# A change to a kernel

A Trainium2 kernel in raw Bass. Each change is traced through the code before it is run; then its result is given, and at the end why.

## The inputs

From the reference program:

~~~python
kernel_name = 'mk_hybrid_d2_jaxref_r8_736aa7'
~~~

The reference program's inputs, by name, type and shape:

~~~text
L0_attn_a_x: float32 [8, 256, 128]
L0_attn_a_W_q: float32 [64, 128]
L0_attn_a_W_k: float32 [64, 128]
L0_attn_a_W_v: float32 [1024, 128]
L0_attn_a_W_nudge: float32 [16, 4, 4]
L0_attn_a_chamber_bonus: float32 [16, 16]
L0_attn_a_W_out: float32 [128, 1024]
L0_attn_a_simple_roots: float32 [4, 4]
L0_attn_b_Wq: float32 [128, 1024]
L0_attn_b_Wk: float32 [128, 512]
L0_attn_b_Wv: float32 [128, 512]
L0_attn_b_Wo: float32 [1024, 128]
L0_ffn_W1: float32 [8, 128, 512]
L0_ffn_b1: float32 [8, 512]
L0_ffn_W2: float32 [8, 512, 128]
L0_ffn_b2: float32 [8, 128]
L0_ffn_Wr: float32 [128, 8]
L0_ffn_br: float32 [8]
L1_attn_a_b: float32 [256, 256]
L1_attn_a_Wqkv: float32 [128, 384]
L1_attn_a_bqkv: float32 [384]
L1_attn_a_Wout: float32 [128, 128]
L1_attn_a_bout: float32 [128]
L1_attn_b_ln_w: float32 [128]
L1_attn_b_ln_b: float32 [128]
L1_attn_b_Wq: float32 [128, 128]
L1_attn_b_Wk: float32 [128, 128]
L1_attn_b_Wv: float32 [128, 256]
L1_attn_b_conv_q: float32 [128, 4]
L1_attn_b_conv_k: float32 [128, 4]
L1_attn_b_conv_v: float32 [256, 4]
L1_attn_b_Wb: float32 [128, 4]
L1_attn_b_Wa: float32 [128, 4]
L1_attn_b_A_log: float32 [4]
L1_attn_b_dt_bias: float32 [4]
L1_attn_b_Wg: float32 [128, 256]
L1_attn_b_norm_w: float32 [64]
L1_attn_b_Wo: float32 [256, 128]
L1_ffn_w_gate: float32 [352, 128]
L1_ffn_w_up: float32 [352, 128]
L1_ffn_w_down: float32 [128, 352]
~~~

## The kernel

This version passes the check below. Parts that the changes do not touch are left out, as marked.

~~~python
from contextlib import ExitStack
import numpy as np
import concourse.bass as bass
from concourse import mybir
from concourse.alu_op_type import AluOpType as ALU
F32 = mybir.dt.float32
BF16 = mybir.dt.bfloat16
I32 = mybir.dt.int32
U32 = mybir.dt.uint32
ACT = mybir.ActivationFunctionType
AX = mybir.AxisListType.X
P = 128
D = 128
B, T = 8, 256
NT = B * T // P
TB = T // P
EPS = 1e-5
STAGES = list(range(8))
# ... lines 19 to 28 stand in the diff
    def sb(self, name, shape, dt=F32):
        return self.ctx.enter_context(self.nc.sbuf_tensor(f"{self.name}_{name}", shape, dt))
    def ps(self, name, shape, dt=F32):
        return self.ctx.enter_context(self.nc.psum_tensor(f"{self.name}_{name}", shape, dt))
    def sem(self, name):
        if not self.sems:
            self.ctx.callback(self.clear)
        self.sems.append(self.nc.alloc_semaphore(name=f"{self.name}_{name}"))
        return self.sems[-1]
# ... lines 38 to 43 stand in the diff
        made = s.sem("made")
        block = ctx.enter_context(nc.Block())
        @block.sync
        def _(sp):
            sp.dma_start(g.x[:], dram["x"].rearrange("(n p) d -> p n d", p=P)).then_inc(g.x_loaded, 16)
            for name, tile, src in g.loads:
                if name not in g.groups:
                    continue
                sp.dma_start(tile, src).then_inc(g.loaded[name], 16)
        @block.gpsimd
        def _(pool):
            nc.gpsimd.memset(g.ident[:], 0.0).then_inc(made, 1)
            nc.gpsimd.memset(g.ones[:], 1.0).then_inc(made, 1)
            nc.gpsimd.memset(g.neg_half[:], -0.5).then_inc(made, 1)
            pool.wait_ge(made, 3)
            nc.gpsimd.affine_select(out=g.ident[:], in_=g.ident[:], compare_op=ALU.not_equal, fill=1.0,
                                    base=0, pattern=[[-1, P]], channel_multiplier=1).then_inc(made, 1)
            nc.gpsimd.affine_select(out=g.strict[:], in_=g.ones[:], compare_op=ALU.is_gt, fill=0.0,
                                    base=0, pattern=[[1, P]], channel_multiplier=-1).then_inc(made, 1)
            nc.gpsimd.memset(g.mask_b[:], -1.0e30).then_inc(made, 1)
            pool.wait_ge(made, 6)
            nc.gpsimd.affine_select(out=g.mask_b[:], in_=g.mask_b[:], compare_op=ALU.is_gt, fill=0.0,
                                    base=0, pattern=[[1, P]], channel_multiplier=-1).then_inc(made, 1)
            nc.gpsimd.tensor_copy(g.ident_b[:], g.ident[:]).then_inc(made, 1)
            nc.gpsimd.iota(g.iota_i[:, 0:32], pattern=[[1, 32]], base=0, channel_multiplier=0).then_inc(made, 1)
            pool.wait_ge(made, 9)
        @block.vector
        def _(dve):
            dve.wait_ge(made, 9)
            nc.vector.tensor_copy(g.iota[:], g.iota_i[:, 0:32]).then_inc(made, 1)
def norm_block(nc, g, name, src, dst, dstT, gain=None, shift=None):
    GROUP = 4
    with ExitStack() as ctx:
# ... lines 77 to 82 left out
        chain, var_ready, rstd_ready, normed, turned, stored = map(
            s.sem, ("chain", "var_ready", "rstd_ready", "normed", "turned", "stored"))
        block = ctx.enter_context(nc.Block())
        @block.vector
        def _(dve):
            dve.wait_ge(g.x_loaded, 16)
            for n in range(NT):
                nc.vector.bn_stats(stats[:, n, :], src[:, n, :]).then_inc(chain, 1)
            dve.wait_ge(chain, NT)
            for n in range(NT):
                nc.vector.bn_aggr(moments[:, n, :], stats[:, n, :]).then_inc(chain, 1)
            dve.wait_ge(chain, 2 * NT)
            nc.vector.tensor_scalar(var_eps[:], moments[:, :, 1], EPS, None, ALU.add).then_inc(var_ready, 1)
            dve.wait_ge(rstd_ready, 1)
            for n in range(NT):
                nc.vector.tensor_scalar(dst[:, n, :], src[:, n, :], moments[:, n, 0:1], rstd[:, n:n + 1],
                                        ALU.subtract, ALU.mult).then_inc(normed, 1)
        @block.gpsimd
        def _(pool):
            pool.wait_ge(var_ready, 1)
            nc.gpsimd.tensor_tensor(rstd[:], var_eps[:], g.neg_half[:, 0:NT], ALU.pow).then_inc(rstd_ready, 1)
        if dstT is not None:
            @block.tensor
            def _(pe):
                for n in range(NT):
                    pe.wait_ge(normed, n + 1)
                    nc.tensor.transpose(tp[:, n // GROUP, n % GROUP * P:n % GROUP * P + P], dst[:, n, :],
                                        g.ident[:]).then_inc(turned, 1)
            @block.scalar
            def _(act):
                if gain is not None:
                    act.wait_ge(g.loaded["L1b"], 16 * g.n_loads["L1b"])
                for c in range(NT // GROUP):
                    act.wait_ge(turned, GROUP * (c + 1))
                    nc.scalar.activation(dstT[:, c * GROUP * P:(c + 1) * GROUP * P], tp[:, c, :], ACT.Identity,
                                         scale=1.0 if gain is None else gain,
                                         bias=0.0 if shift is None else shift).then_inc(stored, 1)
                act.wait_ge(stored, NT // GROUP)
E_, F_ = 8, 512
NS = NT + E_ - 1
FC = F_ // P
def route_block(nc, g, r):
    with ExitStack() as ctx:
# ... lines 126 to 152 left out
        chain, logits_ready, centred, exps_ready, onehot_ready, counts_ready = map(
            s.sem, ("chain", "logits_ready", "centred", "exps_ready", "onehot_ready", "counts_ready"))
        block = ctx.enter_context(nc.Block())
        @block.tensor
        def _(pe):
            pe.wait_ge(g.loaded["moe"], 16 * g.n_loads["moe"])
            for n in range(NT):
                ins = nc.tensor.matmul(lg[:, n, :], lhsT=g.xnT[:, n * P:(n + 1) * P], rhs=g.Wr[:],
                                       start=True, stop=True)
            ins.then_inc(logits_ready, 1)
            pe.wait_ge(onehot_ready, 1)
            nc.tensor.matmul(pre[:], lhsT=g.strict[:], rhs=oh[:], start=True, stop=True)
            nc.tensor.matmul(tot[:], lhsT=g.ones[:], rhs=oh[:], start=True, stop=True).then_inc(counts_ready, 1)
        @block.scalar
        def _(act):
            act.wait_ge(centred, 1)
            nc.scalar.activation(ex[:], first[:], ACT.Exp).then_inc(exps_ready, 1)
        @block.vector
        def _(dve):
# ... lines 172 to 179 left out
            nc.vector.tensor_tensor(first[:], L[:], mxb, ALU.subtract).then_inc(centred, 1)
# ... lines 181 to 210 left out
def experts_block(nc, g, r):
    with ExitStack() as ctx:
# ... lines 213 to 222 left out
        ps_t = s.ps("ps_t", [P, 2, F_])
        ps_y = s.ps("ps_y", [P, 2, F_])
        (scattered, sorted_in, x_turned, xT_ready, h_ready, hb_ready, gelu_ready, h_turned, hT_ready,
         y_ready, y_biased, y_out, gathered, zeroed) = map(s.sem, (
             "scattered", "sorted_in", "x_turned", "xT_ready", "h_ready", "hb_ready", "gelu_ready", "h_turned",
             "hT_ready", "y_ready", "y_biased", "y_out", "gathered", "zeroed"))
        block = ctx.enter_context(nc.Block())
        QUARTER = 6
        parts = [(a, min(a + QUARTER, NS)) for a in range(0, NS, QUARTER)]
        @block.gpsimd
        def _(pool):
            if r.tag == "0":
                nc.gpsimd.memset(xs[:], 0.0).then_inc(zeroed, 1)
                pool.wait_ge(zeroed, 1)
                pool.dma_start(g.sorted_x.rearrange("(n p) d -> p n d", p=P), xs[:]).then_inc(scattered, 16)
                pool.wait_ge(scattered, 16)
            z = 16 if r.tag == "0" else 0
            for n in range(NT):
                pool.indirect_dma_start(out=g.sorted_x, out_offset=bass.IndirectOffsetOnAxis(ap=r.slot[:, n:n + 1], axis=0),
                                        in_=g.xn[:, n, :], in_offset=None).then_inc(scattered, 16)
            pool.wait_ge(y_out, 16 * NS)
            for n in range(NT):
                pool.indirect_dma_start(out=yg[:, n, :], out_offset=None, in_=g.sorted_y,
                                        in_offset=bass.IndirectOffsetOnAxis(ap=r.slot[:, n:n + 1], axis=0)
                                        ).then_inc(gathered, 16)
        @block.sync
        def _(sp):
            z = 16 if r.tag == "0" else 0
            sp.wait_ge(scattered, 16 * NT + z)
            for k, (a, c) in enumerate(parts):
                sp.dma_start(xs[:, a:c, :], g.sorted_x.rearrange("(n p) d -> p n d", p=P)[:, a:c, :]).then_inc(sorted_in, 16)
            for j in range(NS):
                sp.wait_ge(y_biased, j + 1)
                sp.dma_start(g.sorted_y[j * P:(j + 1) * P, :], ys[:, j, :]).then_inc(y_out, 16)
        @block.tensor
        def _(pe):
            def up(j):
                pe.wait_ge(sorted_in, 16 * len(parts))
                if j >= 1:
                    pe.wait_ge(xT_ready, j)
                nc.tensor.transpose(ps_x[:, 0, 0:P], xs[:, j, :], g.ident[:]).then_inc(x_turned, 1)
# ... lines 264 to 292 left out
        def _(act):
            for j in range(NS):
                act.wait_ge(hb_ready, j + 1)
                if j >= 2:
                    act.wait_ge(h_turned, j - 1)
                nc.scalar.activation(h[:, j % 2, :], hb[:, j % 2, :], ACT.Gelu).then_inc(gelu_ready, 1)
                act.wait_ge(h_turned, j + 1)
                if j >= 2:
                    act.wait_ge(y_ready, j - 1)
                nc.scalar.activation(hT[:, j % 2, :, :].rearrange("p c k -> p (c k)"), ps_t[:, j % 2, :], ACT.Copy).then_inc(hT_ready, 1)
# ... lines 303 to 342 left out
H_, DH, DV = 16, 4, 64
GR = 4
HG = H_ // GR
def chamber_prepare_block(nc, g, a):
    HD = H_ * DH
    with ExitStack() as ctx:
# ... lines 349 to 355 stand in the diff
        lerp = s.sb("lerp", [P, NT * H_, 8])
        dif = s.sb("dif", [P, NT * H_, 4])
        bT = s.sb("bT", [P, T])
        mT = s.sb("mT", [P, T])
        pq = s.ps("pq", [P, 4, 512])
        pt = s.ps("pt", [P, 4, 512])
        (chain, qk_ready, squared, n2_ready, rn_ready, qkn_ready, turned, qkT_ready, nudged, sigmoid_ready,
         bonus_ready, bonus_turned, max_ready, max_turned, done) = map(s.sem, (
             "chain", "qk_ready", "squared", "n2_ready", "rn_ready", "qkn_ready", "turned", "qkT_ready", "nudged",
             "sigmoid_ready", "bonus_ready", "bonus_turned", "max_ready", "max_turned", "done"))
        block = ctx.enter_context(nc.Block())
        bank = lambda n: (n // 4, slice(n % 4 * P, n % 4 * P + P))
        pqv = pq[:].rearrange("p a (b c) -> p (a b) c", c=P)
        @block.tensor
        def _(pe):
# ... lines 371 to 376 left out
            for n in range(NT):
                c, sl = bank(n)
                nc.tensor.transpose(pt[:, c, sl], a.qk[:, n, :], g.ident[:]).then_inc(turned, 1)
# ... lines 380 to 385 left out
            for j in range(TB):
                ins = nc.tensor.transpose(pt[:, 0, j * P:(j + 1) * P],
                                          a.bonus[:, j].rearrange("p b h -> p (b h)"), g.ident[:])
            ins.then_inc(bonus_turned, 1)
            pe.wait_ge(max_ready, 1)
            for j in range(TB):
                ins = nc.tensor.transpose(pt[:, 1, j * P:(j + 1) * P], mT[:, j * P:(j + 1) * P], g.ident[:])
            ins.then_inc(max_turned, 1)
        @block.scalar
# ... lines 395 to 412 stand in the diff
            dve.wait_ge(g.loaded["L0a"], 16 * g.n_loads["L0a"])
            cb = g.cb[:].rearrange("p (h c) -> p h c", h=H_)
            link(nc.vector.tensor_tensor(cbd[:], cb[:, :, 8:16], cb[:, :, 0:8], ALU.subtract))
            dve.wait_ge(squared, 1)
# ... lines 417 to 422 stand in the diff
            dve.wait_ge(squared, 2)
# ... lines 424 to 429 stand in the diff
                                         pqv[:, :, 0:HD].rearrange("p n (h d) -> p n h d", d=DH),
                                         norm2[:, 0:NT * H_].rearrange("p (n h) -> p n h", n=NT).unsqueeze(3).to_broadcast([P, NT, H_, DH]),
                                         ALU.mult))
            sgv = sig[:].rearrange("p (n h) r -> p n h r", n=NT)
            lv = lerp[:].rearrange("p (n h) c -> p n h c", n=NT)
# ... lines 435 to 445 stand in the diff
                link(nc.vector.tensor_tensor(dif[:, :, 0:w], dif[:, :, 0:w], sig[:, :, rbit:rbit + 1].to_broadcast([P, NT * H_, w]), ALU.mult))
                if rbit:
                    link(nc.vector.tensor_tensor(lerp[:, :, 0:w], lerp[:, :, 0:w], dif[:, :, 0:w], ALU.add))
            by_tile = lambda m: m[:, :, 0].rearrange("p (b j h) -> p b j h", b=B, j=TB)
            nc.vector.tensor_tensor(a.bonus[:].rearrange("p j b h -> p b j h"), by_tile(lerp), by_tile(dif), ALU.add).then_inc(bonus_ready, 1)
            dve.wait_ge(bonus_turned, 1)
            link(nc.vector.tensor_copy(bT[:], pt[:, 0, 0:T]))
            nc.vector.tensor_tensor_scan(mT[:], bT[:], bT[:], -3.0e38, ALU.max, ALU.max).then_inc(max_ready, 1)
# ... lines 454 to 465 stand in the diff
        o = s.sb("o", [P, 2, TB, H_ * DV])
        oT = s.sb("oT", [P, 8, T])
        ps_s = s.ps("ps_s", [P, SR, 512])
        o_banks = s.ps("ps_o", [P, 2, 512])
        ps_o = [o_banks[:, k, 0:TB * 2 * (DV + 1)].rearrange("p (j h v) -> p j h v", j=TB, h=2) for k in range(2)]
        ps_t = s.ps("ps_t", [P, 2, 512])
# ... lines 472 to 480 stand in the diff
        NV = TB * 2
        NO = TB * 2
        @block.gpsimd
        def _(pool):
# ... lines 485 to 501 stand in the diff
                for h in range(H_):
                    i = b * H_ + h
                    pool.wait_ge(expd, i + 1)
                    diag = pr[:, i % SR, :].rearrange("p (a c) -> p a c", c=P)[:, 0:3:2, :]
                    nc.gpsimd.affine_select(out=diag, in_=diag, compare_op=ALU.is_ge, fill=0.0, base=0,
                                            pattern=[[0, 2], [1, P]], channel_multiplier=-1).then_inc(masked, 1)
                if b + 2 < B:
                    widen(b + 2)
# ... lines 510 to 516 stand in the diff
                        if i % NW >= 2:
                            pe.wait_ge(w_stored, i - 1)
                        elif b >= 1:
                            pe.wait_ge(w_stored, NW * b)
# ... lines 521 to 528 stand in the diff
                        i = NV * b + 2 * j + c
                        if i:
                            pe.wait_ge(v_stored, i)
                        if b >= 2 and c == 0 and j == 0:
                            pe.wait_ge(added, TB * (b - 1))
# ... lines 534 to 536 left out
            def scores(b, h):
                i = b * H_ + h
                if h == 0:
                    pe.wait_ge(w_stored, NW * (b + 1))
                if i >= SR:
                    pe.wait_ge(expd, i - SR + 1)
                t, r = h // GR, slice(h % GR * 32, h % GR * 32 + 32)
                kT, qT = wideT[r, b % 2, 1, t, :], wideT[r, b % 2, 0, t, :]
                nc.tensor.matmul(ps_s[:, i % SR, 0:T], lhsT=kT[:, 0:P], rhs=qT[:, 0:T], start=True, stop=True)
                nc.tensor.matmul(ps_s[:, i % SR, T:T + P], lhsT=kT[:, P:T], rhs=qT[:, P:T], start=True, stop=True).then_inc(scored, 1)
            def values(b, h):
                i = b * H_ + h
                if h == 0:
                    pe.wait_ge(v_stored, NV * (b + 1))
                    pe.wait_ge(kept, 1)
                pe.wait_ge(masked, i + 1)
                k = i // 2
                if k >= 2 and h % 2 == 0:
                    pe.wait_ge(o_ready, k - 1)
# ... lines 556 to 560 left out
            def project(b):
                pe.wait_ge(o_ready, PAIRS * (b + 1))
                for j in range(TB):
                    for c in range(2):
                        i = NO * b + 2 * j + c
                        if i % 2 == 0:
                            pe.wait_ge(w_stored, NW * min(b + 2, B))
                        if i >= 2 and i % 4 >= 2:
                            pe.wait_ge(o_stored, i - 1)
                        for q in range(4):
                            ins = nc.tensor.transpose(ps_t[:, i % 2, q * P:(q + 1) * P],
                                                      o[:, b % 2, j, (4 * c + q) * P:(4 * c + q + 1) * P], g.ident[:])
                        ins.then_inc(o_turned, 1)
                for j in range(TB):
                    pe.wait_ge(o_stored, NO * b + 2 * j + 2)
                    pe.wait_ge(v_stored, NV * min(b + 2, B))
                    if b or j:
                        pe.wait_ge(added, TB * b + j)
# ... lines 579 to 581 left out
                    ins.then_inc(proj, 1)
            prepare(0)
            for b in range(B):
# ... lines 585 to 589 left out
                if b + 1 < B:
# ... lines 591 to 593 left out
        def _(act):
            def prepare(b):
                for i in range(NW * b, NW * b + NW):
                    act.wait_ge(w_turned, i + 1)
                    qk, j = divmod(i % NW, TB)
                    if b >= 2 and i % NW == 0:
                        act.wait_ge(scored, H_ * (b - 1))
                    nc.scalar.activation(wideT[:, b % 2, qk, :, j * P:(j + 1) * P], ps_t[:, i % 2, :].rearrange("p (t c) -> p t c", t=HG),
# ... lines 602 to 610 left out
            for b in range(B):
# ... lines 612 to 617 left out
                if b + 1 < B:
                    prepare(b + 1)
                for i in range(NO * b, NO * b + NO):
                    j, c = divmod(i % NO, 2)
                    act.wait_ge(o_turned, i + 1)
                    if b and i % NO == 0:
                        act.wait_ge(proj, TB * b)
                    nc.scalar.activation(oT[:, 4 * c:4 * c + 4, j * P:(j + 1) * P],
                                         ps_t[:, i % 2, :].rearrange("p (q c) -> p q c", q=4), ACT.Copy).then_inc(o_stored, 1)
# ... lines 627 to 633 stand in the diff
                    if b >= 2 and pair == 0:
                        dve.wait_ge(o_turned, NO * (b - 1))
                    link(nc.vector.reciprocal(rden[:, k % 2], ps_o[k % 2][:, :, :, DV]))
                    nc.vector.tensor_tensor(o[:, b % 2, :, pair * 2 * DV:(pair + 1) * 2 * DV].rearrange("p j (h v) -> p j h v", v=DV),
                                            ps_o[k % 2][:, :, :, 0:DV], rden[:, k % 2].unsqueeze(3).to_broadcast([P, TB, 2, DV]),
                                            ALU.mult).then_inc(o_ready, 1)
                for j in range(TB):
                    dve.wait_ge(proj, TB * b + j + 1)
                    n = b * TB + j
                    nc.vector.tensor_tensor(g.x[:, n, :], ps_v[:, 0:D], g.x[:, n, :], ALU.add).then_inc(added, 1)
def chamber_attention(nc, g):
    with ExitStack() as ctx:
        s = Scope(nc, ctx, "ch")
        norm_block(nc, g, "chln", g.x, g.xn, g.xnT)
        a = type("Chamber", (), {})()
# ... lines 649 to 654 stand in the diff
    with ExitStack() as ctx:
        s = Scope(nc, ctx, "at" + tag)
        NQK = heads + kv_heads
        BK = (NQK + 1) // 2
# ... lines 659 to 679 left out
        (qk_made, rotated, qk_ready, v_made, v_ready, scored, maxed, expd, inverted, scaled, p_turned,
         pT_ready, summed, oT_ready, proj, added, chain) = map(s.sem, (
             "qk_made", "rotated", "qk_ready", "v_made", "v_ready", "scored", "maxed", "expd", "inverted", "scaled",
             "p_turned", "pT_ready", "summed", "oT_ready", "proj", "added", "chain"))
        block = ctx.enter_context(nc.Block())
        N = B * heads
        ahead = lambda b: b + 1
        span = lambda j: slice(0, C0) if j == 0 else slice(C0, SW)
        @block.tensor
        def _(pe):
            pe.wait_ge(g.loaded[w.group], 16 * g.n_loads[w.group])
            def prepare(b):
                for c in range(BK):
# ... lines 693 to 695 left out
                    for u in range(2 * c, min(2 * c + 2, NQK)):
                        ins = nc.tensor.matmul(ps_q[:, u % 2 * T:(u % 2 + 1) * T], lhsT=w.qk[:, u * D:(u + 1) * D],
                                               rhs=g.xnT[:, b * T:(b + 1) * T], start=True, stop=True)
                    ins.then_inc(qk_made, 1)
                for j in range(TB):
# ... lines 701 to 703 left out
                    if b >= NBUF and j == 0:
                        pe.wait_ge(added, TB * (b - NBUF + 1))
                    nc.tensor.matmul(ps_v[:, 0:VW], lhsT=g.xnT[:, n * P:(n + 1) * P], rhs=w.v, start=True, stop=True).then_inc(v_made, 1)
            def scores(i):
# ... lines 708 to 713 left out
                for j in range(TB):
                    out = ps_s[:, i % 2, span(j)]
                    ins = nc.tensor.matmul(out, lhsT=qkT[:, b % NBUF, h, j * P:(j + 1) * P],
                                           rhs=qkT[:, b % NBUF, k, 0:out.shape[1]], start=True, stop=not causal)
                    if causal:
                        ins = nc.tensor.matmul(ps_s[:, i % 2, span(j).stop - P:span(j).stop], lhsT=g.ident_b[:], rhs=g.mask_b[:],
                                               start=False, stop=True)
                ins.then_inc(scored, 1)
            def turn(i):
# ... lines 723 to 725 left out
                for m, (j, k) in enumerate(blocks):
# ... lines 727 to 742 left out
            def project(b):
                pe.wait_ge(oT_ready, heads * (b + 1))
                pe.wait_ge(v_ready, TB * min(b + NBUF, B))
                for j in range(TB):
                    if b or j:
                        pe.wait_ge(added, TB * b + j)
# ... lines 749 to 751 left out
                    ins.then_inc(proj, 1)
# ... lines 753 to 804 left out
        def _(dve):
            dve.wait_ge(g.loaded[w.group], 16 * g.n_loads[w.group])
            link = Chain(dve, chain)
            def prepare(b):
                for c in range(BK):
# ... lines 810 to 812 left out
                    src = ps_q[:, 0:u * T].rearrange("p (u t) -> p u t", u=u)
                    if w.rope:
# ... lines 815 to 817 left out
                        half = P // 2
# ... lines 819 to 821 left out
                        nc.vector.tensor_tensor(dst[1][half:P], src[0:half], sin[0:half], ALU.mult).then_inc(rotated, 1)
# ... lines 823 to 839 left out
            for i in range(N + 3):
                if i < N:
# ... lines 842 to 852 left out
                    nc.vector.reciprocal(inv[:, i % 2, :], total[:, i % 2, :]).then_inc(inverted, 1)
                if 2 <= i < N + 2:
# ... lines 855 to 857 left out
                    if b >= 2 and h == 0:
                        dve.wait_ge(proj, TB * (b - 1))
                    nc.vector.tensor_copy(oT[:, b % 2, h, :], ps_o[:, k % 2, 0:T]).then_inc(oT_ready, 1)
                    if h == heads - 1:
                        for j in range(TB):
                            n = b * TB + j
                            dve.wait_ge(proj, n + 1)
                            if w.o_bias is not None:
                                link(nc.vector.tensor_tensor(g.x[:, n, :], g.x[:, n, :], w.o_bias, ALU.add))
                            nc.vector.tensor_tensor(g.x[:, n, :], ps_v[:, 0:D], g.x[:, n, :], ALU.add).then_inc(added, 1)
# ... lines 868 to 877 left out
    dve_link(nc.vector.tensor_reduce(amax, src, AX, ALU.max, apply_absolute_value=True))
# ... lines 879 to 881 left out
def quantise_round(dve_link, nc, src, inv, unit, magic):
    shape = list(src.shape)
# ... lines 884 to 888 left out
def ffn_weights_block(nc, g):
    W = 6 * P + IP
    with ExitStack() as ctx:
# ... lines 892 to 899 left out
        cleared, loaded, chain, quantised, turned = map(s.sem, ("cleared", "loaded", "chain", "quantised", "turned"))
        block = ctx.enter_context(nc.Block())
        LAST = I_ - 2 * P
        @block.gpsimd
        def _(pool):
            nc.gpsimd.memset(raw[:], 0.0).then_inc(cleared, 1)
        @block.sync
        def _(sp):
            sp.wait_ge(cleared, 1)
            for m, src in enumerate((g.dram["L1_ffn_w_gate"], g.dram["L1_ffn_w_up"])):
                dst = raw[:, m * 3 * P:(m + 1) * 3 * P].rearrange("p (c k) -> p c k", c=3)
                sp.dma_start(dst[:, 0:2, :], src[0:2 * P, :].rearrange("(c p) k -> p c k", p=P)).then_inc(loaded, 16)
                sp.dma_start(dst[0:LAST, 2, :], src[2 * P:I_, :]).then_inc(loaded, 16)
            sp.dma_start(raw[:, 6 * P:6 * P + I_], g.dram["L1_ffn_w_down"]).then_inc(loaded, 16)
        @block.vector
        def _(dve):
            link = Chain(dve, chain)
            dve.wait_ge(loaded, 5 * 16)
            b3 = lambda m: m[:].rearrange("p (b q) -> p b q", q=QB)
            quantise_scales(link, nc, b3(raw), amax[:], scale[:], inv[:])
            link(quantise_round(link, nc, b3(raw), inv[:], b3(unit), b3(magic)))
            nc.vector.tensor_tensor(b3(unit), b3(unit), scale[:].unsqueeze(2).to_broadcast([P, W // QB, QB]),
                                    ALU.mult).then_inc(quantised, 1)
        @block.tensor
        def _(pe):
            pe.wait_ge(quantised, 1)
            for m in range(3):
                for c in range(3):
                    ins = nc.tensor.transpose(tp[:, m, c * P:(c + 1) * P], unit[:, (3 * m + c) * P:(3 * m + c + 1) * P], g.ident[:])
                ins.then_inc(turned, 1)
        @block.scalar
        def _(act):
            act.wait_ge(turned, 3)
            for m in range(2):
                nc.scalar.activation(g.wguT[:, m * I_:(m + 1) * I_], tp[:, m, 0:I_], ACT.Copy)
            nc.scalar.activation(g.wdT[:].rearrange("p c n -> p (c n)"), tp[:, 2, 0:IP], ACT.Copy)
def ffn_block(nc, g, tag):
    with ExitStack() as ctx:
# ... lines 938 to 959 left out
        ps_t = s.ps("ps_t", [P, 2, 512])
        ps_y = s.ps("ps_y", [P, 512])
        (chain, xq_ready, x_turned, x_stored, gated, silu_ready, rounded, hq_ready, h_turned, h_stored, down, added,
         padded) = map(s.sem, ("chain", "xq_ready", "x_turned", "x_stored", "gated", "silu_ready", "rounded", "hq_ready",
                               "h_turned", "h_stored", "down", "added", "padded"))
        block = ctx.enter_context(nc.Block())
        hb = lambda m: m.rearrange("p (b q) -> p b q", q=QB)
        @block.gpsimd
        def _(pool):
            nc.gpsimd.memset(h[:], 0.0).then_inc(padded, 1)
            for n in range(NT):
                pool.wait_ge(rounded, n + 1)
                if n >= 2:
                    pool.wait_ge(h_turned, n - 1)
                nc.gpsimd.tensor_tensor(hb(hq[:, n % 2, :]), hb(hunit[:, n % 2, :]),
                                        hscale[:, n % 2, :].unsqueeze(2).to_broadcast([P, HB, QB]), ALU.mult).then_inc(hq_ready, 1)
        @block.tensor
        def _(pe):
            def up(n):
# ... lines 979 to 981 left out
                nc.tensor.transpose(ps_x[:, 0:P], unit[:, n, :], g.ident[:]).then_inc(x_turned, 1)
# ... lines 983 to 994 left out
            def project(n):
                pe.wait_ge(h_stored, n + 1)
                if n:
                    pe.wait_ge(added, n)
# ... lines 999 to 1008 left out
        def _(act):
# ... lines 1010 to 1015 left out
            for n in range(NT):
# ... lines 1017 to 1025 left out
                nc.scalar.activation(hqT[:, n % 2, :, :].rearrange("p c k -> p (c k)"), ps_t[:, n % 2, 0:IP], ACT.Copy).then_inc(h_stored, 1)
        @block.vector
        def _(dve):
# ... lines 1029 to 1038 left out
            for n in range(NT):
# ... lines 1040 to 1046 left out
                if n >= 1:
                    dve.wait_ge(down, n)
                    nc.vector.tensor_tensor(g.x[:, n - 1, :], ps_y[:, 0:D], g.x[:, n - 1, :], ALU.add).then_inc(added, 1)
            dve.wait_ge(down, NT)
            nc.vector.tensor_tensor(g.x[:, NT - 1, :], ps_y[:, 0:D], g.x[:, NT - 1, :], ALU.add).then_inc(added, 1)
# ... lines 1052 to 1054 left out
def delta_project_block(nc, g, d):
    with ExitStack() as ctx:
# ... lines 1057 to 1065 left out
        zeroed, chain, made, stored, convolved, turned, kept, gate_made, gate_kept = map(s.sem, (
            "zeroed", "chain", "made", "stored", "convolved", "turned", "kept", "gate_made", "gate_kept"))
        block = ctx.enter_context(nc.Block())
        @block.gpsimd
        def _(pool):
            nc.gpsimd.memset(padded[:], 0.0).then_inc(zeroed, 1)
        @block.tensor
        def _(pe):
            pe.wait_ge(g.loaded["L1b"], 16 * g.n_loads["L1b"])
            for m in range(STEPS + 1):
# ... lines 1076 to 1081 left out
                if m >= 1:
                    i = m - 1
                    pe.wait_ge(convolved, i + 1)
                    if i >= 2:
                        pe.wait_ge(kept, i - 1)
# ... lines 1087 to 1096 left out
        def _(act):
            act.wait_ge(zeroed, 1)
            for m in range(STEPS + 1):
# ... lines 1100 to 1105 left out
                if m >= 1:
# ... lines 1107 to 1109 left out
                    nc.scalar.activation(dst[:, k * GROUP:(k + 1) * GROUP, :],
                                         ps_b[:, (m - 1) % 2, :].rearrange("p (n c) -> p n c", n=GROUP), ACT.Silu).then_inc(kept, 1)
# ... lines 1112 to 1133 left out
def delta_decay_block(nc, g, d):
    with ExitStack() as ctx:
# ... lines 1136 to 1146 left out
        norm2 = s.sb("norm2", [P, 2, NT * DH_])
        rnorm = s.sb("rnorm", [P, 2, NT * DH_])
# ... lines 1149 to 1152 left out
        (chain, abs_ready, exp_ready, rate_ready, exponent_ready, decay_ready, squared, summed2, norm_ready, rn_ready, turned, pT_ready, p_turned,
         row_ready, row_out, beta_ready) = map(s.sem, (
             "chain", "abs_ready", "exp_ready", "rate_ready", "exponent_ready", "decay_ready", "squared", "summed2", "norm_ready", "rn_ready", "turned",
             "pT_ready", "p_turned", "row_ready", "row_out", "beta_ready"))
        block = ctx.enter_context(nc.Block())
        by_head = lambda m: m.rearrange("p n (h k) -> p (n h) k", k=HK_)
        @block.scalar
        def _(act):
            act.wait_ge(g.loaded["L1b"], 16 * g.n_loads["L1b"])
            nc.scalar.activation(rate[:], d.A_log[:], ACT.Exp).then_inc(rate_ready, 1)
            act.wait_ge(abs_ready, 1)
            nc.scalar.activation(u[:], az[:], ACT.Exp, scale=-1.0).then_inc(exp_ready, 1)
            for m, src in enumerate((d.q, d.k)):
                if m:
                    act.wait_ge(summed2, m)
                nc.scalar.activation(square[:], src[:], ACT.Square).then_inc(squared, 1)
            act.wait_ge(exponent_ready, 1)
            nc.scalar.activation(decay[:], poly[:], ACT.Exp, scale=-1.0).then_inc(decay_ready, 1)
            nc.scalar.activation(d.beta[:], d.logits[:, :, 0:DH_], ACT.Sigmoid).then_inc(beta_ready, 1)
        @block.gpsimd
        def _(pool):
            pool.wait_ge(norm_ready, 1)
            nc.gpsimd.tensor_tensor(rnorm[:], norm2[:], g.neg_half[:, 0:2 * NH].rearrange("p (a b) -> p a b", a=2), ALU.pow).then_inc(rn_ready, 1)
        @block.tensor
        def _(pe):
            pe.wait_ge(decay_ready, 1)
            nc.tensor.transpose(ps_a[0:NH, 0:P], decay[:].rearrange("p n h -> p (n h)"), g.ident[:]).then_inc(turned, 1)
            pe.wait_ge(pT_ready, 1)
            nc.tensor.transpose(ps_p[:, 0:NH], pT[:], g.ident[0:NH, 0:NH]).then_inc(p_turned, 1)
        @block.sync
        def _(sp):
            sp.wait_ge(row_ready, 1)
            sp.dma_start(g.decay_rows.rearrange("(a b) -> a b", b=P), aT[:]).then_inc(row_out, 16)
            sp.wait_ge(row_out, 16)
        @block.vector
        def _(dve):
# ... lines 1189 to 1205 left out
            nc.vector.tensor_tensor(poly[:], poly[:], rate[:].unsqueeze(1).to_broadcast([P, NT, DH_]), ALU.mult).then_inc(exponent_ready, 1)
            for m in range(2):
                dve.wait_ge(squared, m + 1)
                nc.vector.tensor_reduce(norm2[:, m, :], by_head(square[:]), AX, ALU.add).then_inc(summed2, 1)
            dve.wait_ge(summed2, 2)
            nc.vector.tensor_scalar(norm2[:], norm2[:], 1e-6, None, ALU.add).then_inc(norm_ready, 1)
            dve.wait_ge(rn_ready, 1)
# ... lines 1213 to 1227 left out
def delta_rule_block(nc, g, d):
    LEVELS = 7
    SEQS = NT // 2
    with ExitStack() as ctx:
        s = Scope(nc, ctx, "dlr")
        W = DH_ * P
        half = P // 2
# ... lines 1235 to 1248 left out
        S = s.sb("S", [P, DH_, HV_])
        ps_t = s.ps("ps_t", [P, 512])
# ... lines 1251 to 1255 left out
        (zeroed, chain, turned, t3_ready, sel_ready, products, lt_ready, masked, mt0_ready, m0_turned, m0_ready, x_made, x_ready,
         gain_made, gain_added, kd_ready, u_made, u_ready, s_made, s_ready, kq_made, rhs_ready, o_made, o_ready,
         q_read, scanned) = map(s.sem, (
# ... lines 1259 to 1261 left out
        spread_in = [s.sem(f"spread_in{k}") for k in range(4)]
        block = ctx.enter_context(nc.Block())
        flat = lambda m: m.rearrange("p h t -> p (h t)")
        M = lambda q, c: inverse[:, q % 2, c, 0:W].rearrange("p (h t) -> p h t", h=DH_)
        MT = lambda q, c: inverse[:, q % 2, c, W:2 * W].rearrange("p (h t) -> p h t", h=DH_)
# ... lines 1267 to 1275 left out
        def _(sp):
            for n in range(NT):
                if n >= 4:
                    sp.wait_ge(scanned, n - 3)
                rows = g.decay_rows[n * W:(n + 1) * W].rearrange("(o a) -> o a", o=1)
                sp.dma_start(spread[:, n % 4, :], rows.broadcast_to([P, W])).then_inc(spread_in[n % 4], 16)
        @block.gpsimd
        def _(pool):
            nc.gpsimd.memset(LTm[:], 0.0).then_inc(zeroed, 1)
            nc.gpsimd.memset(X[:], 0.0).then_inc(zeroed, 1)
            pool.wait_ge(g.loaded["L1b"], 16 * g.n_loads["L1b"])
            pool.wait_ge(zeroed, 2)
            for n in range(NT):
                p, c = divmod(n, 2)
                pool.wait_ge(lt_ready, 2 * n + 1)
                for lvl in range(LEVELS):
# ... lines 1292 to 1296 left out
                    nc.gpsimd.tensor_tensor(halves4(LTm[:, c, lvl], lvl, 1), halves4(LT[:, c], lvl, 1),
                                            mask.to_broadcast([P, DH_, half >> lvl, 1 << lvl]), ALU.mult).then_inc(masked, 1)
        @block.tensor
        def _(pe):
# ... lines 1301 to 1360 left out
            def output(r, c):
# ... lines 1362 to 1365 left out
                elif r:
                    pe.wait_ge(o_ready, n)
# ... lines 1368 to 1375 left out
            def read_state(r):
                pe.wait_ge(s_ready, r + 1)
                pe.wait_ge(o_ready, 2 * r + 1)
# ... lines 1379 to 1415 left out
        def _(act):
            def keep_turned(n):
# ... lines 1418 to 1421 left out
                nc.scalar.activation(T3[:, p % 2, c].rearrange("p a t -> p (a t)"), ps_t[:, 0:3 * P], ACT.Copy).then_inc(t3_ready, 1)
# ... lines 1423 to 1455 left out
        def _(dve):
# ... lines 1457 to 1495 left out
            def add_gain(q, lvl, c):
# ... lines 1497 to 1502 left out
                else:
                    last = halves4(MT(q, c), lvl, 1)
# ... lines 1505 to 1547 left out
def delta_output_block(nc, g, d):
    G4 = 4
    with ExitStack() as ctx:
# ... lines 1551 to 1555 left out
        ps_t = s.ps("ps_t", [P, 2, 512])
        ps_y = s.ps("ps_y", [P, 2, 512])
        (chain, squared, reduced, mean_ready, inv_ready, gated, turned, stored, made, added) = map(s.sem, (
            "chain", "squared", "reduced", "mean_ready", "inv_ready", "gated", "turned", "stored", "made", "added"))
        block = ctx.enter_context(nc.Block())
        NG = NT // G4
        @block.scalar
        def _(act):
            for k in range(NG):
                if k:
                    act.wait_ge(reduced, k)
                nc.scalar.activation(square[:], d.o[:, k * G4:(k + 1) * G4, :], ACT.Square).then_inc(squared, 1)
            for n in range(NT):
                act.wait_ge(turned, n + 1)
                if n >= 2:
                    act.wait_ge(made, n - 1)
                nc.scalar.activation(oT[:, n % 2, :], ps_t[:, n % 2, 0:2 * P], ACT.Copy).then_inc(stored, 1)
        @block.gpsimd
        def _(pool):
            pool.wait_ge(mean_ready, 1)
            nc.gpsimd.tensor_tensor(inv[:], mean[:], g.neg_half[:, 0:NT * DH_].rearrange("p (n h) -> p n h", h=DH_), ALU.pow).then_inc(inv_ready, 1)
# ... lines 1577 to 1642 left out
        block = ctx.enter_context(nc.Block())
        @block.sync
        def _(sp):
            sp.dma_start(out.rearrange("(n p) d -> p n d", p=P), g.x[:]).then_inc(g.stored, 16)
            sp.wait_ge(g.stored, 16)
def build(nc, dram, out):
    with ExitStack() as ctx:
# ... lines 1650 to 1654 left out
        g.ident = s.sb("ident", [P, P])
        g.ones = s.sb("ones", [P, P])
        g.strict = s.sb("strict", [P, P])
        g.neg_half = s.sb("neg_half", [P, 512])
# ... lines 1659 to 1661 left out
        g.stored = nc.alloc_semaphore(name="stored")
# ... lines 1663 to 1665 left out
        for group in ("moe", "L0a", "L0b", "L1a", "L1b"):
            g.loaded[group], g.n_loads[group] = nc.alloc_semaphore(name="loaded_" + group), 0
# ... lines 1668 to 1671 left out
        g.ident_b = s.sb("ident_b", [P, P], BF16)
# ... lines 1673 to 1675 left out
        w1.qk, w1.v = w1_qkv, w1_qkv[:, 2 * D:3 * D]
# ... lines 1677 to 1704 left out
        g.decay_rows = nc.dram_tensor("decay_rows", (NT * DH_ * P,), F32, kind="Internal").ap()
# ... lines 1706 to 1708 left out
        g.groups = {group for st in STAGES for group in stage_groups[st]}
# ... lines 1710 to 1738 left out
        w0.qk = s.sb("w0_qk", [P, (QK + KV) * D])
# ... lines 1740 to 1822 left out
~~~

## The check

Each version is built for the chip and then run in the instruction-level simulator with its race detector on. The run must end, and the outputs must be finite and agree with the reference within bounds. A version can fail by a data race, a semaphore race, a deadlock, NaN or inf, wrong values, a read of memory that it has not written, or a refusal by the build. The simulator fills memory that was never written with NaN and refuses most reads of bytes that still belong to an earlier tile.

## Change 1, to the kernel above

~~~diff
--- before.py
+++ after.py
@@ -19,10 +19,14 @@
 class Chain:
     def __init__(self, engine, semaphore):
         self.engine, self.semaphore, self.count = engine, semaphore, 0
-    def __call__(self, instruction):
+    def issue(self, instruction):
         self.count += 1
         instruction.then_inc(self.semaphore, 1)
+    def settle(self):
         self.engine.wait_ge(self.semaphore, self.count)
+    def __call__(self, instruction):
+        self.issue(instruction)
+        self.settle()
 class Scope:
     def __init__(self, nc, ctx, name):
         self.nc, self.ctx, self.name, self.sems = nc, ctx, name, []
@@ -38,6 +42,17 @@
     def clear(self):
         self.nc.clear_and_free_semaphores(self.sems)
         self.nc.all_engine_barrier()
+def rsqrt_refined(link, nc, r, root, x, tmp, last=None):
+    link(nc.vector.reciprocal(r, root))
+    link(nc.vector.tensor_tensor(tmp, r, r, ALU.mult))
+    link(nc.vector.scalar_tensor_tensor(tmp, tmp, -0.5, x, ALU.mult, ALU.mult))
+    link(nc.vector.scalar_tensor_tensor(r, tmp, 1.5, r, ALU.add, ALU.mult))
+def split(link, nc, src, parts, rest):
+    link(nc.vector.tensor_copy(parts[0], src))
+    link(nc.vector.tensor_tensor(rest, src, parts[0], ALU.subtract))
+    link(nc.vector.tensor_copy(parts[1], rest))
+    link(nc.vector.tensor_tensor(rest, rest, parts[1], ALU.subtract))
+    link(nc.vector.tensor_copy(parts[2], rest))
 def load_block(nc, g, dram):
     with ExitStack() as ctx:
         s = Scope(nc, ctx, "load")
@@ -349,7 +364,9 @@
         s = Scope(nc, ctx, "chp")
         square = s.sb("square", [P, NT, 2 * HD])
         norm2 = s.sb("norm2", [P, NT * 2 * H_])
+        root = s.sb("root", [P, NT * 2 * H_])
         rnorm = s.sb("rnorm", [P, NT * 2 * H_])
+        newton = s.sb("newton", [P, NT * 2 * H_])
         qkT = s.sb("qkT", [P, NT, P])
         sig = s.sb("sig", [P, NT * H_, DH])
         cbd = s.sb("cbd", [P, H_, 8])
@@ -395,18 +412,16 @@
         def _(act):
             act.wait_ge(qk_ready, 1)
             nc.scalar.activation(square[:].rearrange("p n c -> p (n c)"), pq[:].rearrange("p a b -> p (a b)"), ACT.Square).then_inc(squared, 1)
+            act.wait_ge(n2_ready, 1)
+            nc.scalar.activation(root[:], norm2[:], ACT.Sqrt).then_inc(rn_ready, 1)
             for c in range(4):
                 act.wait_ge(turned, 4 * (c + 1))
                 nc.scalar.activation(qkT[:, 4 * c:4 * c + 4, :].rearrange("p n c -> p (n c)"), pt[:, c, :], ACT.Copy).then_inc(qkT_ready, 1)
             act.wait_ge(nudged, 1)
             nc.scalar.activation(square[:, :, 0:HD], pqv[:, :, 0:HD], ACT.Square).then_inc(squared, 1)
             nc.scalar.activation(sig[:].rearrange("p (n h) r -> p n (h r)", n=NT), pqv[:, :, HD:2 * HD], ACT.Sigmoid, scale=3.0).then_inc(sigmoid_ready, 1)
-        @block.gpsimd
-        def _(pool):
-            pool.wait_ge(n2_ready, 1)
-            nc.gpsimd.tensor_tensor(rnorm[:], norm2[:], g.neg_half[:], ALU.pow).then_inc(rn_ready, 1)
-            pool.wait_ge(n2_ready, 2)
-            nc.gpsimd.tensor_tensor(rnorm[:, 0:NT * H_], norm2[:, 0:NT * H_], g.neg_half[:, 0:NT * H_], ALU.pow).then_inc(rn_ready, 1)
+            act.wait_ge(n2_ready, 2)
+            nc.scalar.activation(root[:, 0:NT * H_], norm2[:, 0:NT * H_], ACT.Sqrt).then_inc(rn_ready, 1)
         @block.vector
         def _(dve):
             link = Chain(dve, chain)
@@ -417,6 +432,7 @@
             link(nc.vector.tensor_reduce(norm2[:], square[:].rearrange("p n (h d) -> p (n h) d", d=DH), AX, ALU.add))
             nc.vector.tensor_scalar(norm2[:], norm2[:], 1e-24, None, ALU.max).then_inc(n2_ready, 1)
             dve.wait_ge(rn_ready, 1)
+            rsqrt_refined(link, nc, rnorm[:], root[:], norm2[:], newton[:])
             nc.vector.tensor_tensor(a.qk[:].rearrange("p n (h d) -> p (n h) d", d=DH),
                                     pq[:].rearrange("p a (b d) -> p (a b) d", d=DH),
                                     rnorm[:].unsqueeze(2).to_broadcast([P, NT * 2 * H_, DH]), ALU.mult).then_inc(qkn_ready, 1)
@@ -424,6 +440,8 @@
             link(nc.vector.tensor_reduce(norm2[:, 0:NT * H_], square[:, :, 0:HD].rearrange("p n (h d) -> p n h d", d=DH), AX, ALU.add))
             nc.vector.tensor_scalar(norm2[:, 0:NT * H_], norm2[:, 0:NT * H_], 1e-24, None, ALU.max).then_inc(n2_ready, 1)
             dve.wait_ge(rn_ready, 2)
+            half = slice(0, NT * H_)
+            rsqrt_refined(link, nc, rnorm[:, half], root[:, half], norm2[:, half], newton[:, half])
             dve.wait_ge(sigmoid_ready, 1)
             link(nc.vector.tensor_scalar(norm2[:, 0:NT * H_], rnorm[:, 0:NT * H_], float(DH) ** -0.5, None, ALU.mult))
             link(nc.vector.tensor_tensor(a.qk[:, :, 0:HD].rearrange("p n (h d) -> p n h d", d=DH),
@@ -435,11 +453,11 @@
             for n in range(NT):
                 nc.vector.tensor_tensor(lv[:, n], cbd[:], sgv[:, n, :, 3:4].to_broadcast([P, H_, 8]), ALU.mult).then_inc(chain, 1)
                 link.count += 1
-            dve.wait_ge(chain, link.count)
+            link.settle()
             for n in range(NT):
                 nc.vector.tensor_tensor(lv[:, n], lv[:, n], cb[:, :, 0:8], ALU.add).then_inc(chain, 1)
                 link.count += 1
-            dve.wait_ge(chain, link.count)
+            link.settle()
             for rbit in (2, 1, 0):
                 w = 1 << rbit
                 link(nc.vector.tensor_tensor(dif[:, :, 0:w], lerp[:, :, w:2 * w], lerp[:, :, 0:w], ALU.subtract))
@@ -454,12 +472,19 @@
             dve.wait_ge(max_turned, 1)
             nc.vector.tensor_scalar(a.negmax[:].rearrange("p (b j) h -> p j b h", j=TB),
                                     pt[:, 1, 0:T].rearrange("p (j b h) -> p j b h", j=TB, b=B), -1.0, None, ALU.mult).then_inc(done, 1)
+            dve.wait_ge(done, 1)
+            for src, parts in ((a.bonus[:].rearrange("p j b h -> p (j b h)"), a.bonus3), (a.negmax[:].rearrange("p n h -> p (n h)"), a.negmax3)):
+                split(link, nc, src, [parts[:, k, :] for k in range(3)], newton[:, half])
 def chamber_attention_block(nc, g, a):
+    Q_HIGH, Q_MID, Q_LOW = slice(0, 3), slice(3, 6, 2), slice(4, 5)
+    K_LOW, K_MID, K_HIGH = slice(0, 1), slice(1, 6, 4), slice(2, 5)
+    BONUS, MAXIMUM = slice(6 * DH, 6 * DH + 3), slice(6 * DH + 3, 6 * DH + 6)
     with ExitStack() as ctx:
         s = Scope(nc, ctx, "cha")
         SR = 3
-        wide = s.sb("wide", [P, 2, 2, TB, H_, 32])
-        wideT = s.sb("wideT", [P, 2, 2, HG, T])
+        wide = s.sb("wide", [P, 2, 2, TB, H_, 32], BF16)
+        wideT = s.sb("wideT", [P, 2, 2, HG, T], BF16)
+        rest = s.sb("rest", [P, TB, 2 * H_ * DH])
         V = s.sb("V", [P, 2, TB, H_, DV + 1])
         pr = s.sb("pr", [P, SR, T + P])
         rden = s.sb("rden", [P, 2, TB, 2])
@@ -472,9 +497,9 @@
         ps_v = s.ps("ps_v", [P, 512])
         PAIRS = H_ // 2
         (zeroed, widened, w_turned, w_stored, v_ready, v_stored, scored, expd, masked, summed, o_ready,
-         o_turned, o_stored, proj, added, chain, kept) = map(s.sem, (
+         o_turned, o_stored, proj, added, chain, kept, split_ready) = map(s.sem, (
              "zeroed", "widened", "w_turned", "w_stored", "v_ready", "v_stored", "scored", "expd", "masked", "summed",
-             "o_ready", "o_turned", "o_stored", "proj", "added", "chain", "kept"))
+             "o_ready", "o_turned", "o_stored", "proj", "added", "chain", "kept", "split_ready"))
         block = ctx.enter_context(nc.Block())
         HD = H_ * DH
         NW = 4
@@ -485,17 +510,16 @@
             nc.gpsimd.memset(wide[:], 0.0).then_inc(zeroed, 1)
             nc.gpsimd.memset(V[:, :, :, :, DV:DV + 1], 1.0).then_inc(kept, 1)
             pool.wait_ge(zeroed, 1)
-            nc.gpsimd.memset(wide[:, :, 0, :, :, DH:DH + 1], 1.0).then_inc(zeroed, 1)
-            nc.gpsimd.memset(wide[:, :, 1, :, :, DH + 1:DH + 2], 1.0).then_inc(zeroed, 1)
+            nc.gpsimd.memset(wide[:, :, 0, :, :, BONUS], 1.0).then_inc(zeroed, 1)
+            nc.gpsimd.memset(wide[:, :, 1, :, :, MAXIMUM], 1.0).then_inc(zeroed, 1)
             pool.wait_ge(zeroed, 3)
             def widen(b):
                 if b >= 2:
                     pool.wait_ge(w_turned, NW * (b - 1))
-                t = slice(b * TB, b * TB + TB)
-                nc.gpsimd.tensor_copy(wide[:, b % 2, 0, :, :, 0:DH], a.qk[:, t, 0:HD].rearrange("p n (h d) -> p n h d", d=DH)).then_inc(widened, 1)
-                nc.gpsimd.tensor_copy(wide[:, b % 2, 1, :, :, 0:DH], a.qk[:, t, HD:2 * HD].rearrange("p n (h d) -> p n h d", d=DH)).then_inc(widened, 1)
-                nc.gpsimd.tensor_copy(wide[:, b % 2, 0, :, :, DH + 1], a.negmax[:, t, :]).then_inc(widened, 1)
-                nc.gpsimd.tensor_copy(wide[:, b % 2, 1, :, :, DH], a.bonus[:, :, b, :]).then_inc(widened, 1)
+                bonus = a.bonus3[:].rearrange("p k (j b h) -> p j h k b", j=TB, b=B)
+                negmax = a.negmax3[:].rearrange("p k (b j h) -> p j h k b", j=TB, b=B)
+                nc.gpsimd.tensor_copy(wide[:, b % 2, 0, :, :, MAXIMUM], negmax[:, :, :, :, b]).then_inc(widened, 1)
+                nc.gpsimd.tensor_copy(wide[:, b % 2, 1, :, :, BONUS], bonus[:, :, :, :, b]).then_inc(widened, 1)
             widen(0)
             widen(1)
             for b in range(B):
@@ -510,7 +534,8 @@
         @block.tensor
         def _(pe):
             def prepare(b):
-                pe.wait_ge(widened, 4 * (b + 1))
+                pe.wait_ge(widened, 2 * (b + 1))
+                pe.wait_ge(split_ready, b + 1)
                 for qk in range(2):
                     for j in range(TB):
                         i = NW * b + qk * TB + j
@@ -521,8 +546,9 @@
                             if b >= 2:
                                 pe.wait_ge(o_stored, NO * (b - 1))
                         for t in range(HG):
-                            ins = nc.tensor.transpose(ps_t[:, i % 2, t * P:(t + 1) * P],
-                                                      wide[:, b % 2, qk, j, t * GR:(t + 1) * GR, :].rearrange("p h c -> p (h c)"), g.ident[:])
+                            ins = nc.tensor.matmul(ps_t[:, i % 2, t * P:(t + 1) * P],
+                                                   lhsT=wide[:, b % 2, qk, j, t * GR:(t + 1) * GR, :].rearrange("p h c -> p (h c)"),
+                                                   rhs=g.ident_b[:], start=True, stop=True)
                         ins.then_inc(w_turned, 1)
                 for j in range(TB):
                     for c in range(2):
@@ -627,7 +653,35 @@
         @block.vector
         def _(dve):
             link = Chain(dve, chain)
+            def split_qk(b):
+                if b >= 2:
+                    dve.wait_ge(w_turned, NW * (b - 1))
+                t = slice(b * TB, b * TB + TB)
+                rows = lambda qk, groups: wide[:, b % 2, qk, :, :, 0:6 * DH].rearrange("p j h (g d) -> p j h g d", d=DH)[:, :, :, groups, :]
+                source = lambda m, qk: m[:, :, qk * HD:(qk + 1) * HD].rearrange("p j (h d) -> p j h d", d=DH)
+                src = a.qk[:, t, :]
+                for q_groups, k_groups in ((Q_HIGH, K_HIGH), (Q_MID, K_MID), (Q_LOW, K_LOW)):
+                    for j in range(TB):
+                        for qk, groups in enumerate((q_groups, k_groups)):
+                            to = rows(qk, groups)[:, j]
+                            frm = source(src, qk)[:, j].unsqueeze(2).to_broadcast([P, H_, to.shape[2], DH])
+                            ins = nc.vector.tensor_copy(to, frm)
+                            if q_groups == Q_LOW and (j, qk) == (TB - 1, 1):
+                                ins.then_inc(split_ready, 1)
+                            else:
+                                link.issue(ins)
+                    link.settle()
+                    if q_groups != Q_LOW:
+                        for qk, groups in enumerate((q_groups, k_groups)):
+                            link.issue(nc.vector.tensor_tensor(source(rest[:], qk), source(src, qk), rows(qk, groups)[:, :, :, 0, :], ALU.subtract))
+                        link.settle()
+                        src = rest[:]
+            dve.wait_ge(zeroed, 3)
+            split_qk(0)
+            split_qk(1)
             for b in range(B):
+                if b and b + 1 < B:
+                    split_qk(b + 1)
                 for pair in range(PAIRS):
                     k = b * PAIRS + pair
                     dve.wait_ge(summed, 2 * (k + 1))
@@ -649,6 +703,8 @@
         a.qk = g.xn
         a.bonus = s.sb("bonus", [P, TB, B, H_])
         a.negmax = s.sb("negmax", [P, NT, H_])
+        a.bonus3 = s.sb("bonus3", [P, 3, NT * H_], BF16)
+        a.negmax3 = s.sb("negmax3", [P, 3, NT * H_], BF16)
         chamber_prepare_block(nc, g, a)
         chamber_attention_block(nc, g, a)
 def attention_block(nc, g, tag, heads, kv_heads, causal, w):
~~~

### Trace

1. Hunks in order.
 - `Chain` splits into `issue`, `settle` and `__call__`.
 - New helpers `rsqrt_refined` and `split`.
 - Prepare block: new `root` and `newton` ([P,512] fp32). Two ScalarE `Sqrt` calls replace the GpSimd `pow` pair, and DVE runs the refinement. Two waits become `settle`.
 - After `done`, DVE fills `a.bonus3` and `a.negmax3` (bf16, [P,3,256]).
 - Attention block: `wide` and `wideT` become bf16, `rest` [P,2,128] fp32 is new, and so is semaphore `split_ready`.
 - GpSimd `memset`s and copies move to columns 24:27 and 27:30, with `widened` rising by 2 per batch.
 - PE waits change, and the `transpose` becomes a matmul against `g.ident_b`.
 - DVE gains `split_qk`, called for 0, 1, then b+1.

2. `Chain`. `__call__` still counts, increments, then waits. The lerp loops keep `link.count += 1` beside a manual `.then_inc(chain, 1)`, and `settle` waits on the same count. Behaviour is identical.

3. Removed GpSimd block in prepare. Its waits were `n2_ready` 1 and 2, and its increments were `rn_ready` 1 and 2. ScalarE now has both. Can its in-order stream deadlock?
 - ScalarE does Square (squared=1), then waits `n2_ready` 1. DVE reaches that from `squared` 1 alone.
 - Sqrt gives rn_ready=1; DVE refines and raises `qkn_ready`. The ScalarE wait on `turned` comes only after that.
 - Later: `nudged`, Square (squared=2), Sigmoid, then the wait on `n2_ready` 2. DVE raises it after `squared` 2, ahead of its wait on `sigmoid_ready`. No cycle.

4. Hazards on `root`, `norm2`, `newton`.
 - The second Sqrt overwrites `root[:, 0:256]`, which the first refinement read. Every refinement instruction goes through `link`, hence completes before DVE issues the `max` that raises `n2_ready` to 2.
 - `norm2` is rewritten by the second reduce after `rn_ready` 1, so the first Sqrt has finished reading. The scaling into `norm2` follows `rn_ready` 2 and the linked refinement. Ordered.

5. Arithmetic: r=1/root; tmp=r·r; tmp=(tmp·-0.5)·x; r=(tmp+1.5)·r. That is Newton for x^-1/2. With x=1e-24, r=1e12 and r²=1e24, inside fp32. ScalarE's square-root error of tens of ULP is squared away by the step.

6. `split`. Does DVE read `a.bonus` and `a.negmax` after their writes? `bonus` went DVE → `bonus_ready` → PE → `bonus_turned` → DVE; `negmax` is covered by `dve.wait_ge(done, 1)`. `newton[:, half]` is 256 wide, matching (j b h)=2·8·16 and (n h)=16·16. Each step is linked, so bf16 parts and remainders are never stale. Mixed dtypes convert through DVE's fp32 datapath.

7. Column layout. 6·DH=24, BONUS 24:27, MAXIMUM 27:30, with 30 and 31 zero from `memset(wide[:], 0.0)`.
 - Query groups: high 0,1,2; mid 3,5; low 4. Key groups: low 0; mid 1,5; high 2,3,4.
 - Products per group: HL, HM, HH, MH, LH, MM. These are all the terms down to about 2^-16 relative; the dropped ones sit near 2^-24.
 - Query MAXIMUM holds negmax parts against key ones; key BONUS holds bonus parts against query ones. Sum is q·k + bonus + negmax, as before.

8. Views. `negmax3` as "p k (b j h) -> p j h k b" at b gives [P,2,16,3]; the destination has the same shape. `bonus3` uses (j b h), matching `bonus` [P,TB,B,H]. The ones `memset` covers [2,2,16,3] per partition; j and h merge (512 = 16·32), giving three free dims. DVE copies are per j: [P,16,G,4], three free dims. The subtracts are [P,2,16,4]. Both SBUF inputs start at partition 0, so the two-quadrant hazard is absent.

9. `split_qk(0)` by hand. `zeroed`≥3 means all `memset`s of `wide` completed. HIGH: four issues, settle. Two subtracts into `rest`, reading group 0 (query) and group 2 (key), both just written; settle. MID writes 3,5 and 1,5; subtracts read groups 3 and 1; settle. LOW: three issues and a last copy with `split_ready`.

10. Is PE's wait on `split_ready` enough, given that three LOW copies signal only `chain`? They precede the signalling copy on DVE. The Trainium skill gives VectorE a strict FIFO queue and says the next DVE operation does not start until the pipe empties; its stale-read warning concerns same-engine reads without a wait. An engine-attached increment fires on completion of the last of four in that queue. It reads as ordered for PE, though this is the thinnest edge.

11. `rest` reuse: `split_qk(1)` writes `rest` after a settle on its own later HIGH copies, issued behind the last LOW copy of batch 0. That later completion also places the unlinked reader in the past.

12. `wide` reuse. `split_qk(2)` waits `w_turned` 4, and PE's batch 0 gives i=0..3, four increments. `split_qk(7)` waits 24, batches 0..5. GpSimd's `widen` uses the same bound. DVE writes columns 0:24 and GpSimd 24:30, so bytes 0–47 and 48–59 of each 64-byte row are disjoint.

13. `widened`: two increments per `widen`, PE waits 2(b+1): 2 for b=0, 16 for b=7. Matches.

14. Deadlock across DVE and PE. DVE at b=0 has already split 0 and 1. At b=1 it splits 2, needing `w_turned` 4. PE `prepare(2)` needs split_ready=3, raised at DVE's start of b=1, after DVE finishes b=0's `proj` waits. `project(0)` needs w_stored 8, batch 1 only. So prepare(2) is not required for project(0). Exact PE loop lines are left out; `project`'s own bounds and ScalarE's `prepare(b + 1)` before its o copies agree with prepare(b+1) then project(b). At b=6, batch 7 is split; b=7 splits none.

15. PE matmul: lhsT is [128,128] bf16, rhs is `ident_b` bf16, output fp32 [128,128] at t·128 within bank i%2. Four `start=True` matmuls clear bits, not data, and none accumulates, so the earlier columns survive. `ident_b` is written in `load_block` under `made`. Values are already bf16, so the fp32 product and ScalarE's copy into bf16 `wideT` are exact. Score matmuls have both operands bf16, and their banks and waits are untouched.

16. Space. Attention: `wide` and `wideT` drop 16 KiB to 8 KiB each, against +1 KiB `rest` and +3 KiB parts. Prepare gains 4+3 KiB on roughly 43 KiB, below attention's former demand. Comfortable.

17. Weighing: no fault found. The riskiest new access is PE's read of the LOW groups of `wide`, closed by `pe.wait_ge(split_ready, b + 1)` plus VectorE's queue order. The remaining doubt is how the race detector credits that order and the omitted PE loop. The forecast is a pass.

Verdict before the run: it passes the check (chance of passing: 82 in 100).

### Result

The version passed the check.

## Why change 1 passed

A near version failed with a data race:

~~~text
RaceCondition: Single-core race (core 0)
WRITE(cha_rden) without proper synchronization with prior op WRITE(cha_rden) which is DVE instruction #154, but this WRITE is only synchronized with DVE instructions through #153.
Prior Instruction I-3033 : DVE Memset wait:S[cha_chain]>=32 out=[dt.float32@cha_rden_set:[[8, 1], [1, 1]]] mode=Const constant=0  update:S[cha_split_ready]++1
Current Instruction I-3035 : DVE Reciprocal wait:S[cha_summed]>=2 out=[dt.float32@cha_rden_set:[[8, 128], [1, 4]]] in=[dt.float32@cha_ps_o_set+64:[[1024, 128], [65, 4]]]  update:S[cha_chain]++1
~~~

From that version to this one (the hunks that bear on the fault; one other is left out):

~~~diff
--- before.py
+++ after.py
@@ -20,8 +20,12 @@
     def __init__(self, engine, semaphore):
         self.engine, self.semaphore, self.count = engine, semaphore, 0
-    def __call__(self, instruction):
+    def issue(self, instruction):
         self.count += 1
         instruction.then_inc(self.semaphore, 1)
+    def settle(self):
         self.engine.wait_ge(self.semaphore, self.count)
+    def __call__(self, instruction):
+        self.issue(instruction)
+        self.settle()
 class Scope:
     def __init__(self, nc, ctx, name):
@@ -662,11 +666,15 @@
                             to = rows(qk, groups)[:, j]
                             frm = source(src, qk)[:, j].unsqueeze(2).to_broadcast([P, H_, to.shape[2], DH])
-                            link(nc.vector.tensor_copy(to, frm))
-                    if q_groups is not Q_LOW:
+                            ins = nc.vector.tensor_copy(to, frm)
+                            if q_groups == Q_LOW and (j, qk) == (TB - 1, 1):
+                                ins.then_inc(split_ready, 1)
+                            else:
+                                link.issue(ins)
+                    link.settle()
+                    if q_groups != Q_LOW:
                         for qk, groups in enumerate((q_groups, k_groups)):
-                            link(nc.vector.tensor_tensor(source(rest[:], qk), source(src, qk), rows(qk, groups)[:, :, :, 0, :], ALU.subtract))
+                            link.issue(nc.vector.tensor_tensor(source(rest[:], qk), source(src, qk), rows(qk, groups)[:, :, :, 0, :], ALU.subtract))
+                        link.settle()
                         src = rest[:]
-                dve.wait_ge(chain, link.count)
-                nc.vector.memset(rden[0:1, 0, 0, 0:1], 0.0).then_inc(split_ready, 1)
             dve.wait_ge(zeroed, 3)
             split_qk(0)
~~~

The delicate point is how `split_qk` tells PE that all copies into `wide` are done. The last Q_LOW copy carries `ins.then_inc(split_ready, 1)`. The other three go through `link.issue(ins)`, and nothing makes that last copy wait for them. PE's `pe.wait_ge(split_ready, b + 1)` therefore rests on DVE's queue order. The pass and the message's wording, "synchronized with DVE instructions through #153", suggest the checker counts an engine's work in order. The last copy's input `rest` is next written after a later `link.settle()`, on counts from later DVE copies. Its bytes in `wide` are next written after `w_turned`, which follows PE's wait.

The near version signalled through `nc.vector.memset(rden[0:1, 0, 0, 0:1], 0.0).then_inc(split_ready, 1)`. I-3033 waits `cha_chain` >= 32: 12 copies and 4 subtracts per call, two calls, so it belongs to `split_qk(1)`. That write of `rden` raised only `split_ready`, and DVE's own chain wait ended just before it. I-3035, the `reciprocal` into `rden`, waits `summed` >= 2, which does not cover I-3033; the message has it synchronized only through #153, the reach of that chain wait, so two writes to overlapping bytes are unordered. The rule, for VectorE as in the message, is that a rewrite by the same engine still needs a wait or an explicit drain that covers the earlier write. Signalling from the real last copy removes the extra write.

On a chip. No chip run of this version is shown, and a pass in the simulator leaves that open.

The trace in hindsight. The forecast was right. Steps 10 and 11 decided it: the signal on the last Q_LOW copy and the reuse of `rest`. The pass settles step 10's doubt about how the race detector credits queue order, for the checker only.

Step 10, "the next DVE operation does not start until the pipe empties", is false as a general rule: the skill page on VectorE adds that an operation that is not held starts earlier. FIFO order remains.

Step 16, "roughly 43 KiB", is false: the printed prepare tiles sum to 38.5 KiB before the change and 42.5 KiB with `root` and `newton`. Its conclusion stands.

Step 14 rested partly on the left-out PE loop; the pass settles that no deadlock follows.

To carry over. When a completion signal moves onto the last of several unlinked DVE writes, check that the engine's order covers the earlier ones and that every buffer the signalling instruction touches is next written only behind a wait or an explicit drain that covers it. A dummy write added merely to carry a signal needs that same check on its own target.
